# A change to a kernel

A Trainium2 kernel in raw Bass. Each change is traced through the code before it is run; then its result is given, and at the end why.

## The inputs

From the reference program:

~~~python
kernel_name = 'mk_metaformer_d1_conv_nchw256_r2_008c9d'
~~~

The reference program's inputs, by name, type and shape:

~~~text
x: float32 [4, 128, 32, 32]
L0_conv_qkv_cmp_w: float32 [128, 384]
L0_conv_qkv_cmp_b: float32 [384]
L0_conv_qkv_slc_w: float32 [128, 384]
L0_conv_qkv_slc_b: float32 [384]
L0_conv_cmpk_w1: float32 [2048, 256]
L0_conv_cmpk_b1: float32 [256]
L0_conv_cmpk_w2: float32 [256, 128]
L0_conv_cmpk_b2: float32 [128]
L0_conv_cmpv_w1: float32 [2048, 256]
L0_conv_cmpv_b1: float32 [256]
L0_conv_cmpv_w2: float32 [256, 128]
L0_conv_cmpv_b2: float32 [128]
L0_conv_pos_embed: float32 [1, 16, 128]
L0_conv_win_qkv_w: float32 [128, 384]
L0_conv_win_qkv_b: float32 [384]
L0_conv_win_proj_w: float32 [128, 128]
L0_conv_win_proj_b: float32 [128]
L0_conv_win_bias_table: float32 [169, 4]
L0_conv_proj_cmp_w: float32 [128, 128]
L0_conv_proj_cmp_b: float32 [128]
L0_conv_proj_slc_w: float32 [128, 128]
L0_conv_proj_slc_b: float32 [128]
L0_conv_gate_w1: float32 [128, 32]
L0_conv_gate_b1: float32 [32]
L0_conv_gate_w2: float32 [32, 3]
L0_conv_gate_b2: float32 [3]
L0_ffn_Wr: float32 [128, 8]
L0_ffn_br: float32 [8]
L0_ffn_ln_g: float32 [8, 128]
L0_ffn_ln_b: float32 [8, 128]
L0_ffn_W1: float32 [8, 128, 512]
L0_ffn_b1: float32 [8, 512]
L0_ffn_W2: float32 [8, 512, 128]
L0_ffn_b2: float32 [8, 128]
~~~

## The kernel

This version passes the check below. Parts that the changes do not touch are left out, as marked.

~~~python
import concourse.bass as bass
from concourse import mybir
import itertools
import math
from contextlib import ExitStack
F32 = mybir.dt.float32
U32 = mybir.dt.uint32
ALU = mybir.AluOpType
ACT = mybir.ActivationFunctionType
AX = mybir.AxisListType
B, C, H, W = 4, 128, 32, 32
N = H * W
NT = N // 128
HT = NT // 2
HEADS, HD = 4, 32
# ... lines 16 to 23 left out
WS = 7
GRID = 5
WTOK = WS * WS
# ... lines 27 to 31 left out
NWIN = GRID * GRID
NVW = (NWIN + 7) // 8
NPAIR = (NWIN + 1) // 2
NGRP = (NPAIR + 1) // 2
# ... lines 36 to 41 left out
NRING = 3
PSLOT = 6
O_LAG = 6
PW_LAG, OW_LAG = 2, 3
# ... lines 46 to 48 left out
WPARTS = [(0, 10), (10, 10), (20, 5)]
ROW = C + 2
SPLIT = 3
# ... lines 52 to 97 left out
def psum_plan():
# ... lines 99 to 119 left out
    for b in range(B):
# ... lines 121 to 134 left out
        for g in range(W_EARLY, NGRP + OW_LAG):
# ... lines 136 to 141 left out
            if 0 <= g - OW_LAG < NGRP:
                extra(f"OW{g - OW_LAG}@{b}")
            if g == SEL_STEP:
                put(2, f"sel@{b}")
        for t in range(NT + F_LAG):
# ... lines 147 to 171 left out
            if t == TAB_AT and b == SPLIT:
# ... lines 173 to 214 left out
def pair_rows(p):
    return 64 * (len(windows_of(p)) - 1) + WTOK
def group_shape(g):
    return HEADS * len(pairs_of(g)), pair_rows(2 * g)
def windows_of(p):
    return [w for w in (2 * p, 2 * p + 1) if w < NWIN]
def head_at(g, i, h):
    return ((h // 2 * len(pairs_of(g)) + i) * 2 + h % 2) * WTOK
def build(nc, x, wqkv_c, wqkv_s, wqkv_w, w1k, w1v, w2k, w2v, gate_w1, gate_w2, projs, wr, fw1, fw2, fb1,
          fgb, fb2, bias_tab, cols_d, rows_d, ident_d, bias_d, before_d, pad_d, xs_d, z_d, t_d, out):
    plan, fills = psum_plan()
    with ExitStack() as ctx:
        def sb(name, shape, dt=F32):
            return ctx.enter_context(nc.sbuf_tensor(name, shape, dt))
        def sem(name):
            return ctx.enter_context(nc.semaphore(name))
# ... lines 231 to 244 left out
        before = sb("before", [128, 128])
        ones = sb("ones", [128, 128])
        wbias = sb("wbias", [128, 2, 2, 2 * WTOK])
# ... lines 248 to 253 left out
        def col(name, p0=0, p1=128):
            return cols[p0:p1, COL[name]:COL[name] + 1]
# ... lines 256 to 260 left out
        xhatT = sb("xhatT", [128, H, W])
        xblk = sb("xblk", [128, NBLK, NPOS])
        xwin = sb("xwin", [128, NWIN, WPAD])
# ... lines 264 to 269 left out
        owT = sb("owT", [128, N])
# ... lines 271 to 277 left out
        r_vw = sb("r_vw", [128, NWIN * C])
        vw = r_vw[0:WTOK, :].rearrange("p (w c) -> p w c", w=NWIN)
        pos_rows = r_vw[:, 0:2 * C]
        b1k = sb("b1k", [128, 2])
        kbdw = sb("kbdw", [128, 2, NWIN * WTOK])
        kbd = sb("kbd", [128, 2, 256])
        qwT = sb("qwT", [128, NWIN * WTOK])
# ... lines 285 to 289 left out
        R = sb("R", [128, 6192])
        PT = R[:, 0:2 * HEADS * PSLOT * 128].rearrange("p (a h n) -> p a h n", a=2, h=HEADS)
# ... lines 292 to 296 left out
        WIN = 2 * HEADS * WTOK
# ... lines 298 to 305 left out
        wx_room = sb("wx_room", [128, WROOM * W1X])
        xrow_room = sb("xrow_room", [128, XROOM * ROW])
        g_cmp, g_win = wx_room[:, 0:N], wx_room[:, N:2 * N]
# ... lines 309 to 383 left out
        bank_full = [sem(f"bank_full{i}") for i in range(8)]
        bank_read = [sem(f"bank_read{i}") for i in range(8)]
        const_in, proj_in, wk_in, wv_in = sem("const_in"), sem("proj_in"), sem("wk_in"), sem("wv_in")
        w2_in, win_in, tail_in, ffn_in = sem("w2_in"), sem("win_in"), sem("tail_in"), sem("ffn_in")
        bias_in = sem("bias_in")
        x_in, out_done = sem("x_in"), [sem(f"out_done{i}") for i in range(2)]
        zeroed, bq_ready = sem("zeroed"), sem("bq_ready")
        var_ready, rstd_ready = sem("var_ready"), sem("rstd_ready")
        xhat_tok_ready, xblk_ready = sem("xhat_tok_ready"), sem("xblk_ready")
        xwin_ready = sem("xwin_ready")
        hk_ready = sem("hk_ready")
        gate_exp_ready, gates_ready, rzs_ready = sem("gate_exp_ready"), sem("gates_ready"), sem("rzs_ready")
        max_ready, prob_ready = sem("max_ready"), sem("prob_ready")
        wscore_half = sem("wscore_half")
        impcol_ready, sel_ready, xg_in = sem("impcol_ready"), sem("sel_ready"), sem("xg_in")
        xg_ready = sem("xg_ready")
# ... lines 400 to 405 stand in the diff
        t_ready, t_stored = sem("t_ready"), sem("t_stored")
        pay_ready, pay2_ready, scattered = sem("pay_ready"), sem("pay2_ready"), sem("scattered")
        dve_done = sem("dve_done")
        table_step, tail_ready, table_in = sem("table_step"), sem("tail_ready"), sem("table_in")
        tab_columns = sem("tab_columns")
        pad_in, t_in = sem("pad_in"), sem("t_in")
        xrow_in = [sem(f"xrow_in{i}") for i in range(XRING)]
        wx_ready = sem("wx_ready")
        y_out = [sem(f"y_out{i}") for i in range(XRING)]
        y_ready = sem("y_ready")
        zz_in = [[sem(f"zz_in{i}{j}") for j in range(2)] for i in range(2)]
        sum_half, sum_ready, dest_ready = sem("sum_half"), sem("sum_ready"), sem("dest_ready")
        def bank(name):
            k = plan[name][0]
            return ps[:, 512 * k:512 * k + 512]
        def filled(name):
            k, n = plan[name]
            return bank_full[k], n + 1
        def copied(name):
            k, n = plan[name]
            return bank_read[k], n + 2
        def full_sem(name):
            return bank_full[plan[name][0]]
        def read_sem(name):
            return bank_read[plan[name][0]]
        def two_banks(name):
            k = plan[name][0]
            return ps[:, 512 * k:512 * k + 1024].rearrange("p (a n) -> p a n", a=2)
# ... lines 434 to 439 stand in the diff
            return y_out[n % XRING], 16 * (n // XRING + 1)
        def last_of_batch(b):
            return b in (SPLIT - 1, B - 1)
        def wparts(dst, i):
            w0, nw = WPARTS[i]
            return dst[..., w0 * WTOK:(w0 + nw) * WTOK], nw * WTOK
        block = ctx.enter_context(nc.Block())
        @block.sync
        def _(sp):
# ... lines 449 to 455 left out
            for j in range(2):
                for i in range(2):
                    sp.dma_start(wbias[64 * j:64 * j + WTOK, :, i, :], bias_tab.rearrange("r (a n) -> r a n", a=2))\
# ... lines 459 to 469 left out
            sp.wait_ge(*filled("xt1@0"))
            sp.dma_start(x_sb[:, :], x[1, :, :]).then_inc(x_in, 16)
            for b in range(B):
                if b + 2 < B:
                    sp.wait_ge(*filled(f"xt1@{b + 1}"))
# ... lines 475 to 477 left out
                sp.nop(nofuse=True)
# ... lines 479 to 481 left out
                if b + 2 == B:
# ... lines 483 to 490 left out
                    sp.wait_ge(*filled(f"xt1@{b + 1}"))
# ... lines 492 to 500 left out
            def rows_written(q):
                if q:
                    sp.wait_ge(pad_in, 16 * (1 + E))
                sp.wait_ge(scattered, 16 * 2 * NT * (B if q else SPLIT))
# ... lines 505 to 511 left out
            def load_sums(b):
                done = NDONE if b < SPLIT else NALL
                for n in range(done - XRING, done):
                    sp.wait_ge(*row_stored(n))
                if b >= 2:
                    sp.wait_ge(*filled(f"out1@{b - 2}"))
# ... lines 518 to 524 left out
            sp.wait_ge(*filled(f"SW{NGRP - 1}@{B - 1}"))
            for n in range(NALL):
# ... lines 527 to 531 left out
                if n == STEP_OS + XRING:
                    sp.wait_ge(*filled(f"Os1@{B - 1}"))
# ... lines 534 to 541 left out
        def _(pool):
            gp = nc.gpsimd
            gp.memset(minus_half[:, :], -0.5)
            gp.memset(euler[:, :], math.e)
            gp.memset(ones[:, :], 1.0).then_inc(zeroed, 1)
            gp.memset(xwin[:, :, :], 0.0).then_inc(zeroed, 1)
            gp.memset(gw2_sb[:, :], 0.0).then_inc(zeroed, 1)
            gp.memset(wbias[:, :, :, :], 0.0).then_inc(zeroed, 1)
# ... lines 550 to 553 left out
            gp.memset(kbd[:, :, :], 0.0).then_inc(zeroed, 1)
            def inverse_root(k):
                pool.wait_ge(var_ready, k + 1)
                gp.tensor_tensor(rstd[:, :], vpe[:, :], minus_half[:, :], ALU.pow).then_inc(rstd_ready, 1)
            def second_inverse_root(k, b):
                inverse_root(k)
                pool.wait_ge(rstd_ready, k + 1)
                gp.tensor_tensor(var2[:, 0, :], rstd[:, :], mv[:, :, 1], ALU.mult).then_inc(rstd2_step, 1)
                pool.wait_ge(rstd2_step, 5 * b + 1)
                gp.tensor_tensor(var2[:, 1, :], var2[:, 0, :], rstd[:, :], ALU.mult).then_inc(rstd2_step, 1)
                pool.wait_ge(rstd2_step, 5 * b + 2)
                gp.tensor_scalar(var2[:, 0, :], var2[:, 1, :], EPS_T, None, ALU.add).then_inc(rstd2_step, 1)
                pool.wait_ge(rstd2_step, 5 * b + 3)
                gp.tensor_tensor(rstd2[:, :], var2[:, 0, :], minus_half[:, :], ALU.pow).then_inc(rstd2_step, 1)
                pool.wait_ge(rstd2_step, 5 * b + 4)
                gp.tensor_tensor(var2[:, 1, :], rstd2[:, :], rstd[:, :], ALU.mult).then_inc(rstd2_step, 1)
            def windows_of_image(h):
                pool.wait_ge(*copied(f"xh0@{h}"))
                pool.wait_ge(*copied(f"xh1@{h}"))
                if h > 0:
                    pool.wait_ge(*filled(f"vw{NVW - 1}@{h - 1}"))
                    pool.wait_ge(*filled(f"qw{len(WPARTS) - 1}@{h - 1}"))
                pool.nop(nofuse=True)
                for wr in range(GRID):
                    nr = min(WS, H - WS * wr)
                    for wc, nw in ((0, GRID - 1), (GRID - 1, 1)):
                        ncol = WS if wc == 0 else W - WS * wc
                        last = gp.tensor_copy(
                            xwin[:, GRID * wr + wc:GRID * wr + wc + nw, 0:WTOK].rearrange("p w (r c) -> p w r c", r=WS)[:, :, 0:nr, 0:ncol],
                            xhatT[:, WS * wr:WS * wr + nr, WS * wc:WS * wc + nw * ncol].rearrange("p r (w c) -> p w r c", w=nw))
                last.then_inc(xwin_ready, 1)
            def blocks_of_image(h):
# ... lines 586 to 588 left out
                for br in range(H // KS):
                    last = gp.tensor_copy(
# ... lines 591 to 593 left out
            def windows(b):
                for g in range(NGRP + 1):
                    if g < NGRP:
                        n, np_ = group_shape(g)
                        pool.wait_ge(wmax_ready, b * NGRP + g + 1)
                        v = tw[g % 3][0:np_, 0:n * WTOK].rearrange("p (a m) -> p a m", m=WTOK)
                        gp.tensor_tensor(v, v, nmw[0:np_, g % 3, 0:n].unsqueeze(2).to_broadcast([np_, n, WTOK]),
                                         ALU.add).then_inc(wsub_ready, 1)
                    if g >= 1:
                        n, np_ = group_shape(g - 1)
                        k = (g - 1) % 3
                        pool.wait_ge(wrz_ready, b * NGRP + g)
                        v = ew[k][0:np_, 0:n * WTOK].rearrange("p (a m) -> p a m", m=WTOK)
                        gp.tensor_tensor(v, v, rZw[0:np_, k, 0:n].unsqueeze(2).to_broadcast([np_, n, WTOK]),
                                         ALU.mult).then_inc(wprob_ready, 1)
                    if g in (3, 4):
                        pool.wait_ge(sel_ready, b + 1)
                        pool.nop(nofuse=True)
                        n = (NSEL - SEL_SP) // 2
                        for i in range(SEL_SP + n * (g - 3), SEL_SP + n * (g - 2)):
# ... lines 614 to 619 stand in the diff
                    if k:
                        pool.wait_ge(pay_ready, b + 1)
                    pool.nop(nofuse=True)
                gp.indirect_dma_start(xs_d, bass.IndirectOffsetOnAxis(pos[:, NT * k + t:NT * k + t + 1], 0),
                                      pay[:, k, t, :], None).then_inc(scattered, 16)
            def scatter_rows(b):
                sent = rows_ahead(b)
                for i in range((2 * NT - sent) // 2):
                    if b + 1 < SPLIT:
                        pool.wait_ge(max_ready, (b + 1) * 2 * NT + NT + i + 1)
                    for j in (sent + 2 * i, sent + 2 * i + 1):
                        scatter_row(b, j // NT, j % NT)
            def rows_ahead(b):
                return ROWS_EARLY if b == B - 2 else 0
            def expert_step(k):
                n = k - Y_LAG
                if not 0 <= n < NALL:
                    return
                pool.wait_ge(y_ready, n + 1)
                pool.nop(nofuse=True)
                gp.indirect_dma_start(z_d, bass.IndirectOffsetOnAxis(xrow(n)[:, C + 1:C + 2].bitcast(U32), 0),
                                      yrow(n), None).then_inc(y_out[n % XRING], 16)
            def second_pay(b):
                pool.wait_ge(xn_ready, 2 * b + 2)
                gp.tensor_copy(pay[:, 1, :, 0:C], pay[:, 0, :, 0:C]).then_inc(pay2_ready, 1)
            def second_weight(b):
                pool.wait_ge(ldif_ready, b + 1)
                gp.tensor_tensor(ldif[:, 1, :], euler[:, :], ldif[:, 0, :], ALU.pow).then_inc(lexp_ready, 1)
# ... lines 648 to 650 left out
            for b in range(B):
                h, prev = b + 1, b - 1
                if h < B:
                    inverse_root(2 * b + 1)
                if prev >= 0:
                    for j in range(rows_ahead(prev)):
                        scatter_row(prev, j // NT, j % NT)
                windows(b)
                if h < B:
                    windows_of_image(h)
# ... lines 661 to 666 stand in the diff
                expert_step(k)
            second_inverse_root(2 * B - 1, B - 1)
            for k in range(STEP_OS + 1, STEP_RK + 1):
                expert_step(k)
                if k == STEP_TT - 1:
                    second_pay(B - 1)
                if k == STEP_RT:
# ... lines 674 to 681 left out
        def _(act):
            sc = nc.scalar
            def copy_out(name, dst, src=None, bias=None, scale=1.0):
                act.wait_ge(*filled(name))
                src = bank(name) if src is None else src
                if bias is None:
                    ins = sc.activation(dst, src, ACT.Copy)
                else:
                    ins = sc.activation(dst, src, ACT.Identity, bias=bias, scale=scale)
                ins.then_inc(read_sem(name), 1)
# ... lines 692 to 695 left out
            def block_keys(h, i):
                copy_out(f"kc{i}@{h}", kcT[:, 16 * i:16 * i + 16, :].rearrange("p r c -> p (r c)"), bias=col("bk_c"))
            def block_values(h, i):
                copy_out(f"vc{i}@{h}", vcT[:, 16 * i:16 * i + 16, :].rearrange("p r c -> p (r c)"), bias=col("bv_c"))
            def queries(name, dst, i, which):
                copy_out(name, dst[:, 512 * i:512 * i + 512], bias=bq_scaled[:, which:which + 1], scale=SCALE)
            def router_input(b, i):
                copy_out(f"tt{i}@{b}", xtT[:, 512 * i:512 * i + 512])
            def window_queries(b, i):
                dst, n = wparts(qwT, i)
                copy_out(f"qw{i}@{b}", dst, bank(f"qw{i}@{b}")[:, 0:n], bias=col("bq_w"))
            def window_values(b, g):
                name = f"vw{g}@{b}"
                act.wait_ge(*filled(name))
                for j in range(2):
                    n = len(range(8 * g + j, min(8 * g + 8, NWIN), 2))
                    if n:
                        last = sc.activation(vw[:, 8 * g + j:min(8 * g + 8, NWIN):2, :],
                                             bank(name)[WPAD * j:WPAD * j + WTOK, 0:n * C].rearrange("p (w c) -> p w c", c=C), ACT.Copy)
                last.then_inc(read_sem(name), 1)
            def window_keys(h, i):
                name = f"kw{i}@{h}"
                act.wait_ge(*filled(name))
                for k, (mask, bias) in enumerate((("even", "bk_we"), ("odd", "bk_wo"))):
                    dst, n = wparts(kbdw[:, k, :], i)
                    last = sc.activation(dst, bank(name)[:, 0:n], ACT.Identity, bias=col(bias), scale=col(mask))
                last.then_inc(read_sem(name), 1)
            def key_blocks(h):
                name = f"k2@{h}"
                act.wait_ge(*filled(name))
                act.wait_ge(zeroed, 5)
                for k, (mask, bias) in enumerate((("even", "b2ke"), ("odd", "b2ko"))):
                    last = sc.activation(kbd[:, k, 0:NB], bank(name)[:, 0:NB], ACT.Identity, bias=col(bias), scale=col(mask))
                last.then_inc(read_sem(name), 1)
            def hidden_from_bank(name, dst, biases):
                act.wait_ge(*filled(name))
                for a in range(2):
                    last = sc.activation(dst[:, a, :], bank(name)[:, NB * a:NB * a + NB], ACT.Gelu, bias=biases[a])
                last.then_inc(read_sem(name), 1)
            def hidden_keys_in_place(h):
                act.wait_ge(*copied(f"mk@{h}"))
                for a in range(2):
                    last = sc.activation(hk[:, a, :], hk[:, a, :], ACT.Gelu, bias=b1k[:, a:a + 1])
                last.then_inc(hk_ready, 1)
            def gate_hidden(h):
                name = f"gh@{h}"
                act.wait_ge(*filled(name))
                sc.activation(gh[:, 0:QTOK], bank(name)[:, 0:QTOK], ACT.Gelu, bias=col("gate_b1")).then_inc(read_sem(name), 1)
            def gate_exp(h):
                act.wait_ge(*copied(f"gv@{h}"))
                sc.activation(ge[:, :, :], ge[:, :, :], ACT.Exp, scale=-1.0).then_inc(gate_exp_ready, 1)
            def exps(b, s, t, m):
                act.wait_ge(max_ready, b * 2 * NT + (NT if s == "s" else 0) + t + 1)
                for h in range(HEADS):
                    name = f"S{s}{t}{'ab'[h // 2]}@{b}"
                    total = Z[:, t % NRING, h:h + 1] if s == "c" else Zs[:, t, h:h + 1]
                    last = sc.activation(Pb[t % NRING][:, h, 0:m], bank(name)[:, (h % 2) * m:(h % 2) * m + m], ACT.Exp,
                                         bias=nmx[:, t % NRING, h:h + 1], accum_out=total)
                    if h % 2:
                        last.then_inc(read_sem(name), 1)
            def second_chunk(b, s, t, m1):
                name = f"T{s}{t}b@{b}"
                act.wait_ge(*filled(name))
                dst = PT[0:m1, 1, :, 128 * (t % PSLOT):128 * (t % PSLOT) + 128]
                src = bank(name)[0:m1, :].rearrange("p (h n) -> p h n", h=HEADS)
                if s == "c":
                    sc.activation(dst, src, ACT.Copy, accum_out=impacc[0:m1, 1, t:t + 1]).then_inc(read_sem(name), 1)
                else:
                    sc.activation(dst, src, ACT.Copy).then_inc(read_sem(name), 1)
            def second_pay(b):
                act.wait_ge(xn_ready, 2 * b + 2)
                sc.activation(pay[:, 1, :, 0:C], pay[:, 0, :, 0:C], ACT.Copy).then_inc(pay2_ready, 1)
            def second_weight(b):
                act.wait_ge(ldif_ready, b + 1)
                sc.activation(ldif[:, 1, :], ldif[:, 0, :], ACT.Exp).then_inc(lexp_ready, 1)
            def opening():
# ... lines 772 to 784 left out
                hidden_from_bank("mv@0", hv, [col(f"b1v{a}") for a in range(2)])
                key_blocks(0)
                gate_exp(0)
            def gates_by_channels(b, which, dst):
                for i in range(2):
                    copy_out(f"{which}{i}@{b}", dst[:, 512 * i:512 * i + 512])
# ... lines 791 to 795 left out
            def compressed_tiles(b):
                h, prev = b + 1, b - 1
                for t in range(NT + F_LAG):
# ... lines 799 to 837 left out
                            for i in range(2):
                                block_keys(h, i)
                        gates_by_rows(b)
                    if t == 9 and h < B:
                        for i in range(2):
                            block_values(h, i)
                    if t == 10:
# ... lines 845 to 850 stand in the diff
                    if g < NGRP:
                        n, np_ = group_shape(g)
                        act.wait_ge(wsub_ready, b * NGRP + g + 1)
                        sc.activation(ew[g % 3][0:np_, 0:n * WTOK], tw[g % 3][0:np_, 0:n * WTOK], ACT.Exp)\
                          .then_inc(wexp_ready, 1)
                    if 0 <= g - PW_LAG < NGRP:
                        for p in pairs_of(g - PW_LAG):
                            np_ = pair_rows(p)
                            name = f"PW{p}@{b}"
                            act.wait_ge(*filled(name))
# ... lines 861 to 866 stand in the diff
                h = b + 1
                for t in range(NT + F_LAG):
                    if t < NT:
                        exps(b, "s", t, 256)
                    if 0 <= t - C_LAG < NT:
                        second_chunk(b, "s", t - C_LAG, 128)
                    if t == T_LAG - 1:
# ... lines 874 to 876 left out
                    if t == NT and h < B:
                        hidden_keys_in_place(h)
                        hidden_from_bank(f"mv@{h}", hv, [col(f"b1v{a}") for a in range(2)])
                        gate_hidden(h)
                    if t == NT + 1:
                        selected_scales(b, 1)
                    if t == NT + 1 and h < B:
                        key_blocks(h)
                    if t == NT + 2 and h < B:
                        for i in range(2):
                            queries(f"qc{i}@{h}", qT, i, 0)
                    if t == STEP_AT - 1 and h == B:
                        act.wait_ge(ffn_in, 16 * (HC + 3))
                        act.wait_ge(*copied("tb0"))
                        for n in range(W_AHEAD):
                            expert_weights(n)
                    if t >= STEP_AT and h == B:
                        expert_step(t - STEP_AT)
            def expert_weights(n):
                if n == NTILE[0]:
                    act.wait_ge(*copied("tb1"))
                e = act.value_load(tab_i[0:1, 0, n:n + 1], min_val=0, max_val=E - 1)
                if n >= WRING:
                    act.wait_ge(*copied(f"fh{n - WRING + H_LAG}"))
                sc.activation(wx(n), fw_sb[:, bass.ds(e, 1), 0:W1X].rearrange("p a n -> p (a n)"), ACT.Copy)\
                  .then_inc(wx_ready, 1)
            def expert_step(k):
# ... lines 904 to 908 left out
                act.wait_ge(*filled(f"fh{k}"))
                if n >= 4:
                    act.wait_ge(*filled(f"fx{n - 4 + Y_LAG}"))
                for c in range(HC):
                    last = sc.activation(hT(n)[:, 128 * c:128 * c + 128], bank(f"fh{k}")[:, C * c:C * c + C], ACT.Gelu,
                                         bias=wx(n)[:, O_B1 + c:O_B1 + c + 1])
                last.then_inc(read_sem(f"fh{k}"), 1)
# ... lines 916 to 947 left out
        def _(dve):
# ... lines 949 to 957 left out
            ve.tensor_scalar(bq_scaled[:, :], cols[:, COL["bq_c"]:COL["bq_c"] + 2], SCALE, None, ALU.mult).then_inc(bq_ready, 1)
# ... lines 959 to 964 left out
            def row_sums(src, tiles=range(NT), started=None):
                for t in tiles:
                    last = ve.bn_stats(stats[:, t, :], src[:, t, :])
# ... lines 968 to 970 left out
            def row_variances(eps):
                dve.nop(nofuse=True)
# ... lines 973 to 976 left out
            def normalised(k, src, dst, ready):
                dve.wait_ge(rstd_ready, k + 1)
                for t in range(NT):
                    last = ve.tensor_scalar(dst[:, t, :], src[:, t, :], mv[:, t, 0:1], rstd[:, t:t + 1],
                                            ALU.subtract, ALU.mult)
                    if t % 4 == 3:
                        last.then_inc(ready, 1)
            def window_keys(h, i):
                name = f"kw{i}@{h}"
                dve.wait_ge(*filled(name))
                for k, mask in enumerate(("even", "odd")):
                    dst, n = wparts(kbdw[:, k, :], i)
                    last = ve.tensor_scalar(dst, bank(name)[:, 0:n], col("bk_w"), col(mask), ALU.add, ALU.mult)
                last.then_inc(read_sem(name), 1)
            def compressed_values_and_gates(h):
                name = f"gv@{h}"
                dve.wait_ge(*filled(name))
# ... lines 994 to 998 left out
                ve.tensor_tensor(v_sb[0:M1, 1, :], bank(name)[0:M1, C:2 * C], rows[0:M1, ROW_B2V:ROW_B2V + C],
                                 ALU.add).then_inc(read_sem(name), 1)
# ... lines 1001 to 1005 left out
            def selected_scales(b, i):
# ... lines 1007 to 1009 left out
                ve.tensor_tensor(z_by_token(i).rearrange("p (t h d) -> p t h d", t=HT, h=HEADS),
                                 rZs[:, q, :].unsqueeze(3).to_broadcast([128, HT, HEADS, HD]),
                                 gtok[:, q, 1:2].unsqueeze(3).to_broadcast([128, HT, HEADS, HD]), ALU.mult)\
                  .then_inc(rzs_ready, 1)
            def branch_output(b, s, i):
                name, scale = f"O{s}{i}@{b}", f"{'gc' if s == 'c' else 'zs'}{i}@{b}"
                dst, by = (ocT, g_cmp) if s == "c" else (osT, z_slc)
                dve.wait_ge(*copied(scale))
                dve.wait_ge(*filled(name))
                ve.tensor_tensor(dst[:, 512 * i:512 * i + 512], bank(name), by[:, 512 * i:512 * i + 512], ALU.mult)\
                  .then_inc(read_sem(name), 1)
            def maxima(b, s, t, m):
                dve.wait_ge(*filled(f"S{s}{t}a@{b}"))
                dve.wait_ge(*filled(f"S{s}{t}b@{b}"))
# ... lines 1024 to 1027 left out
            def divide(b, t):
                dve.wait_ge(*copied(f"Sc{t}b@{b}"))
                link(ve.reciprocal(rZ[:, t % NRING, :], Z[:, t % NRING, :]))
                for h in range(HEADS):
                    v = Pb[t % NRING][:, h, 0:NB]
                    last = ve.tensor_scalar(v, v, rZ[:, t % NRING, h:h + 1],
                                            None, ALU.mult)
                last.then_inc(prob_ready, 1)
            def first_chunk(b, s, t):
                name = f"T{s}{t}a@{b}"
                dve.wait_ge(*filled(name))
                dst = PT[:, 0, :, 128 * (t % PSLOT):128 * (t % PSLOT) + 128]
                src = bank(name).rearrange("p (h n) -> p h n", h=HEADS)
                if s == "c":
                    ve.tensor_scalar(dst, src, 1.0, None, ALU.mult, ALU.add,
                                     accum_out=impacc[:, 0, t:t + 1]).then_inc(read_sem(name), 1)
                else:
                    ve.tensor_copy(dst, src).then_inc(read_sem(name), 1)
            def window_scores(b, g):
                n, np_ = group_shape(g)
                k, m, half = g % 3, n * WTOK, n * WTOK // 2
                dve.wait_ge(*filled(f"SW{g}@{b}"))
                dve.wait_ge(wscore_half, b * NGRP + g + 1)
                ve.scalar_tensor_tensor(
# ... lines 1052 to 1054 left out
                    op0=ALU.mult, op1=ALU.add).then_inc(read_sem(f"SW{g}@{b}"), 1)
                dve.wait_ge(*copied(f"SW{g}@{b}"))
                ve.tensor_reduce(nmw[0:np_, k, 0:n], tw[k][0:np_, 0:m].rearrange("p (a m) -> p a m", m=WTOK),
                                 AX.X, ALU.max, negate=True).then_inc(wmax_ready, 1)
            def window_sums(b, g):
                n, np_ = group_shape(g)
                k = g % 3
                dve.wait_ge(wexp_ready, b * NGRP + g + 1)
                link(ve.tensor_reduce(Zw[0:np_, k, 0:n],
                                      ew[k][0:np_, 0:n * WTOK].rearrange("p (a m) -> p a m", m=WTOK),
                                      AX.X, ALU.add))
                ve.reciprocal(rZw[0:np_, k, 0:n], Zw[0:np_, k, 0:n]).then_inc(wrz_ready, 1)
            def window_outputs(b, q):
                name = f"OW{q}@{b}"
                dve.wait_ge(*filled(name))
                for w in range(4 * q, min(4 * q + 4, NWIN)):
                    r0, nr, c0, ncol = window(w)
                    last = ve.scalar_tensor_tensor(
                        out=owT[:, :].rearrange("p (r c) -> p r c", c=W)[:, r0:r0 + nr, c0:c0 + ncol],
                        in0=bank(name)[:, WTOK * (w % 4):WTOK * (w % 4) + WTOK]
                        .rearrange("p (r c) -> p r c", r=WS)[:, 0:nr, 0:ncol], scalar=col("bv_w"),
                        in1=g_win.rearrange("p (r c) -> p r c", c=W)[:, r0:r0 + nr, c0:c0 + ncol],
                        op0=ALU.add, op1=ALU.mult)
                last.then_inc(read_sem(name), 1)
            def top_blocks(b):
                name = f"imp@{b}"
                dve.wait_ge(*filled(name))
                ve.tensor_copy(imprun[0:1, 0, :], bank(name)[0:1, 0:NB]).then_inc(read_sem(name), 1)
                dve.wait_ge(*copied(name))
                dve.nop(nofuse=True)
                link(ve.max(top[0:1, 0:8], imprun[0:1, 0, :]))
                dve.nop(nofuse=True)
                ve.max_index(topi[0:1, 0:8], top[0:1, 0:8], imprun[0:1, 0, :])
                link(ve.match_replace(imprun[0:1, 1, :], top[0:1, 0:8], imprun[0:1, 0, :], -1.0))
                dve.nop(nofuse=True)
                link(ve.max(top[0:1, 8:16], imprun[0:1, 1, :]))
                dve.nop(nofuse=True)
                link(ve.max_index(topi[0:1, 8:16], top[0:1, 8:16], imprun[0:1, 1, :]))
                ve.tensor_scalar(topc[0:1, :], topi[0:1, :], float(NBLK - 1), None, ALU.min).then_inc(sel_ready, 1)
            def flip(b, half, bias):
                name = f"sel@{b}"
                dve.wait_ge(*filled(name))
                last = ve.tensor_scalar(kdup[:, :, :, :],
                                        bank(name)[:, NSEL * NPOS * half:NSEL * NPOS * (half + 1)]
                                        .rearrange("p (k s) -> p k s", s=NPOS)
                                        .unsqueeze(2).to_broadcast([128, NSEL, 2, NPOS]), col(bias), None, ALU.add)
                if half:
                    last.then_inc(read_sem(name), 1)
# ... lines 1103 to 1107 left out
                link(ve.tensor_scalar(khalf[:, :, :], kflip[:, :, 0, :], col("m0"), None, ALU.mult))
            def selected_keys(b):
                flip(b, 0, "bk_s")
                for h in range(HEADS):
                    p0, p1 = HD * h, HD * h + HD
                    last = ve.scalar_tensor_tensor(
                        out=kbd[p0:p1, h % 2, :].rearrange("p (k i) -> p k i", i=NPOS), in0=kflip[p0:p1, :, 1, :],
                        scalar=col("m1", p0, p1), in1=khalf[p0:p1, :, :], op0=ALU.mult, op1=ALU.add)
                last.then_inc(kbd_sel_ready, 1)
                dve.wait_ge(kbd_sel_ready, b + 1)
            def selected_values(b):
                flip(b, 1, "bv_s")
                ve.scalar_tensor_tensor(
                    out=vselT[:, :].rearrange("p (k i) -> p k i", i=NPOS), in0=kflip[:, :, 1, :],
                    scalar=col("m1"), in1=khalf[:, :, :], op0=ALU.mult, op1=ALU.add).then_inc(vselT_ready, 1)
            def image_half(b, j):
# ... lines 1124 to 1126 left out
                dve.wait_ge(*filled(name))
                ve.tensor_tensor(t_tok[:, q, :].rearrange("p t c -> p (t c)"), bank(name),
                                 x_tok[b % 2][:, q, :].rearrange("p t c -> p (t c)"), ALU.add)\
                  .then_inc(read_sem(name), 1)
                dve.wait_ge(*copied(name))
                row_sums(t_tok, range(HT * j, HT * j + HT), t_ready if j and b + 1 < B else None)
            def router_logits(b):
                name = f"rt@{b}"
                dve.wait_ge(*filled(name))
                ve.tensor_tensor(lg[:, :, :], bank(name)[:, 0:NT * E].rearrange("p (t e) -> p t e", e=E),
                                 std2[:, :].unsqueeze(2).to_broadcast([128, NT, E]), ALU.mult)\
                  .then_inc(read_sem(name), 1)
# ... lines 1139 to 1141 left out
            def router_maxima(b):
                dve.wait_ge(*copied(f"rt@{b}"))
                dve.nop(nofuse=True)
# ... lines 1145 to 1148 left out
            def router_choices(b):
                dve.nop(nofuse=True)
# ... lines 1151 to 1160 left out
            def router_weights(b):
# ... lines 1162 to 1164 left out
                link(ve.tensor_tensor(wtop[:, 1, :], wtop[:, 0, :], ldif[:, 1, :], ALU.mult))
# ... lines 1166 to 1169 left out
            def ranks(b):
                name = f"rk@{b}"
                dve.wait_ge(*filled(name))
                last = ve.tensor_tensor(rkb[:, :, :], bank(name)[:, 0:NT * E].rearrange("p (t e) -> p t e", e=E),
                                        rows[:, ROW_BASE:ROW_BASE + E].unsqueeze(1).to_broadcast([128, NT, E]), ALU.add)
                if last_of_batch(b):
                    last = ve.tensor_copy(cnt[:, int(b >= SPLIT), :], bank(name)[:, NT * E:NT * E + E])
                last.then_inc(read_sem(name), 1)
# ... lines 1178 to 1182 left out
            def rows_of_picks(b):
                dve.wait_ge(*copied(f"rk@{b}"))
                for i in range(2):
                    last = ve.tensor_tensor(oneh[:, i, :, :], oneh[:, i, :, :], rkb[:, :, :], ALU.mult)
# ... lines 1187 to 1189 left out
            def payload(b):
# ... lines 1191 to 1193 left out
                for t in range(NT):
                    last = ve.tensor_scalar(pay[:, 0, t, 0:C], t_tok[:, t, :], mv[:, t, 0:1], var2[:, 1, t:t + 1],
                                            ALU.subtract, ALU.mult)
# ... lines 1197 to 1199 left out
            def opening():
# ... lines 1201 to 1205 left out
                for i in range(2):
                    name = f"vc{i}@0"
                    dve.wait_ge(*filled(name))
                    ve.tensor_scalar(vcT[:, 16 * i:16 * i + 16, :].rearrange("p r c -> p (r c)"), bank(name),
                                     col("bv_c"), None, ALU.add).then_inc(read_sem(name), 1)
                window_keys(0, 0)
                window_keys(0, 2)
                dve.wait_ge(*filled("pb"))
                ve.tensor_copy(pos_rows, bank("pb")[:, 0:2 * C]).then_inc(read_sem("pb"), 1)
                dve.wait_ge(*filled("pc"))
                ve.tensor_tensor(b1k[:, :], bank("pc")[:, 0:2], cols[:, COL["b1k0"]:COL["b1k0"] + 2], ALU.add)\
                  .then_inc(read_sem("pc"), 1)
                compressed_values_and_gates(0)
                gates(0)
            def compressed_tiles(b):
                h, prev = b + 1, b - 1
                for t in range(NT + F_LAG):
# ... lines 1223 to 1243 left out
                    if t == 5 and h < B:
                        if prev >= 0:
                            dve.wait_ge(*filled(f"xh1@{b}"))
# ... lines 1247 to 1262 left out
            def window_stage(b):
# ... lines 1264 to 1270 left out
                for g in range(W_EARLY, NGRP + OW_LAG):
                    if g == SEL_STEP + 1:
                        selected_keys(b)
                    if g == SEL_STEP + 2:
                        selected_values(b)
                    if g < NGRP:
                        window_scores(b, g)
                    if g <= NGRP:
                        window_sums(b, g - 1)
                    if 0 <= g - OW_LAG < NGRP:
# ... lines 1281 to 1287 stand in the diff
                        maxima(b, "s", t, 256)
                    if 0 <= t - C_LAG < NT:
                        first_chunk(b, "s", t - C_LAG)
                    if t == HT + 1:
                        selected_scales(b, 0)
                    if t == O_LAG + 1:
                        branch_output(b, "s", 0)
# ... lines 1295 to 1298 left out
                    if b == SPLIT:
# ... lines 1300 to 1332 left out
            def running_sums(stages):
                n = 2 ** stages
                for i, (k0, k1) in enumerate(((0, 1), (1, 2), (2, 1), (1, 2))[0:stages]):
                    src, dst = run[k0], run[k1]
                    step(ve.tensor_tensor(dst[:, E:E + n], src[:, E:E + n], src[:, E - 2 ** i:E - 2 ** i + n], ALU.add))
            def list_columns(q, first_row):
                m = NTILE[q]
                if q:
                    dve.wait_ge(*filled("tb0"))
                ve.tensor_scalar(tab[0:m, 0:1], tabf[0:m, 0:1], float(E - 1), None, ALU.min)
                ve.tensor_tensor(tab[0:m, 1:2], first_row, col("j128", 0, m), ALU.add).then_inc(tab_columns, 1)
            def first_list():
                m = NTILE[0]
                step(ve.tensor_scalar(past[0:m, 0, 0:E], run[1][0:m, E:2 * E], col("j", 0, m), None, ALU.is_le))
                step(ve.tensor_scalar(past[0:m, 1, 0:E], run[0][0:m, E:2 * E], -128.0, float(CAP), ALU.mult, ALU.add))
                step(ve.tensor_tensor(past[0:m, 1, 0:E], past[0:m, 1, 0:E], past[0:m, 0, 0:E], ALU.mult))
# ... lines 1349 to 1353 left out
            def second_list_parts():
# ... lines 1355 to 1358 left out
                step(ve.scalar_tensor_tensor(out=jump[:, :], in0=jump[:, :], scalar=128.0,
                                             in1=rows[:, ROW_JUMP:ROW_JUMP + 2 * E], op0=ALU.mult, op1=ALU.add))
            def second_list():
                m = NTILE[1]
                step(ve.tensor_scalar(past[0:m, 0, :], run[2][0:m, E:3 * E], col("j", 0, m), None, ALU.is_le))
                ve.tensor_tensor(past[0:m, 1, :], past[0:m, 0, :], rows[0:m, ROW_NEXT:ROW_NEXT + 2 * E], ALU.mult)
                step(ve.tensor_tensor(past[0:m, 2, :], past[0:m, 0, :], jump[0:m, :], ALU.mult))
                step(ve.tensor_reduce(tabf[0:m, :], past[0:m, 1:3, :], AX.X, ALU.add))
                step(ve.scalar_tensor_tensor(out=tabf[0:m, 1:2], in0=marks[0:m, 0:1], scalar=128.0,
                                             in1=tabf[0:m, 1:2], op0=ALU.mult, op1=ALU.add))
                list_columns(1, tabf[0:m, 1:2])
            def table_rows(q):
                m, at_ = NTILE[q], NTILE[0] * q
                dve.wait_ge(*filled(f"tb{q}"))
                ve.tensor_copy(tab_i[:, :, at_:at_ + m],
                               bank(f"tb{q}")[0:1, 0:256].rearrange("p (k j) -> p k j", k=2)[:, :, 0:m])\
                  .then_inc(read_sem(f"tb{q}"), 1)
                dve.wait_ge(*copied(f"tb{q}"))
            def expert_step(k):
                name, n = f"fx{k}", k - Y_LAG
                dve.wait_ge(*filled(name))
# ... lines 1380 to 1383 left out
                if k < NALL:
                    dve.wait_ge(wx_ready, k + 1)
                    if k >= 4:
                        dve.wait_ge(*filled(f"fh{k - 4 + H_LAG}"))
                    last = ve.tensor_scalar(xe[:, k % 4, :], bank(name)[:, C:2 * C], wx(k)[:, O_G:O_G + 1],
                                            wx(k)[:, O_LB:O_LB + 1], ALU.mult, ALU.add)
                last.then_inc(read_sem(name), 1)
                if 0 <= n + 1 < NALL:
                    expert_of[n + 1] = dve.value_load(tab_i[0:1, 0, n + 1:n + 2], min_val=0, max_val=E - 1)
                if 0 <= n < NALL:
# ... lines 1394 to 1396 left out
                    ve.tensor_scalar(yrow(n), yb[:, n % 2, :], xrow(n)[:, C:C + 1], None, ALU.mult)\
# ... lines 1398 to 1460 left out
        def _(pe):
# ... lines 1462 to 1468 left out
            def transposes(name, srcs, k, m):
                claim(name)
                for j, src in enumerate(srcs):
                    last = tr(bank(name)[0:m, k * j:k * j + k], src, ident[0:k, 0:k])
# ... lines 1473 to 1493 left out
            def gate_hidden(h):
                name = f"gh@{h}"
                claim(name)
                for q in range(NQ):
                    last = mm(bank(name)[GH * q:GH * q + GH, 0:QTOK], gw1_sb[:, :], xhatT[:, QTOK // W * q:QTOK // W * (q + 1), :],
                              start=True, stop=True)
                last.then_inc(full_sem(name), 1)
            def window_projection(b, name, k, i):
                w0, nw = WPARTS[i]
                project(f"{name}{i}@{b}", qkvw_sb[:, C * k:C * k + C], xwin[:, w0:w0 + nw, 0:WTOK], nw * WTOK)
            def window_values(b, g):
                name = f"vw{g}@{b}"
                claim(name)
                for i, w in enumerate(range(8 * g, min(8 * g + 8, NWIN), 2)):
                    nw = min(2, NWIN - w)
                    last = mm(bank(name)[0:WPAD * nw, C * i:C * i + C], xwin[:, w:w + nw, :].rearrange("p w m -> p (w m)"),
                              qkvw_sb[:, 2 * C:3 * C], start=True, stop=True)
                last.then_inc(full_sem(name), 1)
            def key_layer(h, steps_):
                for step in steps_:
                    a, s = divmod(step, NPOS)
# ... lines 1515 to 1518 left out
                    r, c = divmod(s, KS)
# ... lines 1520 to 1524 left out
            def value_layer(h, steps_):
                for step in steps_:
                    a, s = divmod(step, NPOS)
# ... lines 1528 to 1531 left out
                    r, c = divmod(s, KS)
# ... lines 1533 to 1547 left out
            def compressed_values_and_gates(h):
# ... lines 1549 to 1551 left out
                pe.nop(nofuse=True)
# ... lines 1553 to 1557 left out
                pe.nop(nofuse=True)
# ... lines 1559 to 1571 left out
            def first_scores(h):
                pe.wait_ge(*copied(f"qc1@{h}"))
                pe.wait_ge(*copied(f"k2@{h}"))
                pe.nop(nofuse=True)
# ... lines 1576 to 1597 left out
            def window_scores(b, g):
# ... lines 1599 to 1602 left out
                for i, p in enumerate(pairs_of(g)):
                    for j, w in enumerate(windows_of(p)):
                        for k in range(2):
                            p0 = 64 * k
                            last = mm(scores_of[64 * j:64 * j + WTOK, k, 2 * WTOK * i:2 * WTOK * (i + 1)],
                                      qwT[p0:p0 + 64, WTOK * w:WTOK * w + WTOK],
                                      kbdw[p0:p0 + 64, :, WTOK * w:WTOK * w + WTOK], start=True, stop=True)
                            if i == len(pairs_of(g)) - 1 and j == len(windows_of(p)) - 1:
                                last.then_inc(wscore_half if k else full_sem(f"SW{g}@{b}"), 1)
            def window_turns(b, q):
                pe.wait_ge(wprob_ready, b * NGRP + q + 1)
                for i, p in enumerate(pairs_of(q)):
# ... lines 1615 to 1617 left out
                    pe.nop(nofuse=True)
                    for h in range(HEADS):
                        o = head_at(q, i, h)
                        last = tr(bank(name)[0:WTOK, 128 * h:128 * h + np_],
                                  ew[q % 3][0:np_, o:o + WTOK], ident[0:np_, 0:np_])
                    last.then_inc(full_sem(name), 1)
            def window_outputs(b, q):
                name = f"OW{q}@{b}"
                claim(name)
                for i, p in enumerate(pairs_of(q)):
                    pe.wait_ge(*copied(f"PW{p}@{b}"))
                    pe.nop(nofuse=True)
                    for j, w in enumerate(windows_of(p)):
                        for h in range(HEADS):
                            last = mm(bank(name)[HD * h:HD * h + HD, WTOK * (w % 4):WTOK * (w % 4) + WTOK],
                                      vw[:, w, HD * h:HD * h + HD], ptw[0:WTOK, p % 4, h, 64 * j:64 * j + WTOK],
                                      start=True, stop=True)
                last.then_inc(full_sem(name), 1)
# ... lines 1636 to 1639 left out
            def gates_by_rows(b):
                transposes(f"gb@{b}", [gtok[:, HT * j:HT * j + HT, :].rearrange("p t g -> p (t g)") for j in range(2)], 128, 3 * HT)
            def selected_scales(b, i):
                pe.wait_ge(rzs_ready, 2 * b + i + 1)
                transposes(f"zs{i}@{b}", [z_by_token(i)[:, C * t:C * t + C] for t in range(HT)], 128, 128)
            def two_branches_by_tokens(b, j):
                if j == 0:
# ... lines 1647 to 1652 stand in the diff
                for t in range(HT):
                    for i, src in ((0, ocT), (2, owT)):
                        mm(bank(f"pj{j}@{b}")[:, C * t:C * t + C], src[:, 128 * (HT * j + t):128 * (HT * j + t) + 128],
                           proj_sb[:, i, :], start=False, stop=False)
            def third_branch_by_tokens(b, j):
                pe.wait_ge(*copied(f"Os{j}@{b}"))
                for t in range(HT):
# ... lines 1660 to 1666 left out
            def router_logits(b):
# ... lines 1668 to 1671 left out
                pe.nop(nofuse=True)
# ... lines 1673 to 1686 left out
            def opening():
# ... lines 1688 to 1709 left out
                for a in range(2):
                    last = mm(bank("pc")[:, a:a + 1], pos_rows[:, C * a:C * a + C], col("quads"),
# ... lines 1712 to 1720 left out
            def compressed_tiles(b):
                h, prev = b + 1, b - 1
                for t in range(NT + F_LAG):
# ... lines 1724 to 1770 left out
                    if t == 10:
                        window_values(b, 2)
                        window_values(b, 3)
                        gates_by_channels(b, "gw", 2)
                    if t >= NT + 1:
                        if t == NT + 1:
# ... lines 1777 to 1779 left out
                            pe.nop(nofuse=True)
                        window_scores(b, t - NT - 1)
            def window_stage(b):
# ... lines 1783 to 1792 left out
                for g in range(W_EARLY, NGRP + OW_LAG):
                    if g < NGRP:
                        window_scores(b, g)
                    if g == NGRP + 1:
                        for i in range(2):
                            pe.wait_ge(*copied(f"qs{i}@{b}"))
                        pe.nop(nofuse=True)
# ... lines 1800 to 1803 left out
                    if 0 <= g - PW_LAG < NGRP:
                        window_turns(b, g - PW_LAG)
                    if 0 <= g - OW_LAG < NGRP:
                        if g == OW_LAG:
                            pe.wait_ge(*copied(f"vw{NVW - 1}@{b}"))
                        window_outputs(b, g - OW_LAG)
# ... lines 1810 to 1819 left out
            def selected_tiles(b):
                h = b + 1
                for t in range(NT + F_LAG):
# ... lines 1823 to 1831 left out
                    if t == O_LAG + 1:
                        pe.wait_ge(*copied(f"vt@{b}"))
                        pe.nop(nofuse=True)
# ... lines 1835 to 1848 left out
                    if t == TAB_AT and b == SPLIT:
# ... lines 1850 to 1928 left out
def kernel(**inputs):
# ... lines 1930 to 1941 left out
    for s, k in (("c", "cmp"), ("s", "slc"), ("w", "win")):
        bias = p[f"qkv_{k}_b" if s != "w" else "win_qkv_b"]
# ... lines 1944 to 2010 left out
~~~

## The check

Each version is built for the chip and then run in the instruction-level simulator with its race detector on. The run must end, and the outputs must be finite and agree with the reference within bounds. A version can fail by a data race, a semaphore race, a deadlock, NaN or inf, wrong values, a read of memory that it has not written, or a refusal by the build. The simulator fills memory that was never written with NaN and refuses most reads of bytes that still belong to an earlier tile.

## Change 1, to the kernel above

~~~diff
--- before.py
+++ after.py
@@ -400,6 +400,7 @@
         kbd_sel_ready, vselT_ready = sem("kbd_sel_ready"), sem("vselT_ready")
         wmax_ready, wsub_ready, wexp_ready = sem("wmax_ready"), sem("wsub_ready"), sem("wexp_ready")
         wrz_ready, wprob_ready = sem("wrz_ready"), sem("wprob_ready")
+        last_windows = sem("last_windows")
         xn_ready = sem("xn_ready")
         rstd2_step = sem("rstd2_step")
         ldif_ready, lexp_ready, picks_ready = sem("ldif_ready"), sem("lexp_ready"), sem("picks_ready")
@@ -434,6 +435,20 @@
         def window(w):
             r, c = divmod(w, GRID)
             return WS * r, min(WS, H - WS * r), WS * c, min(WS, W - WS * c)
+        def window_pieces(q):
+            pieces = []
+            for w in range(4 * q, min(4 * q + 4, NWIN)):
+                r, c = divmod(w, GRID)
+                if pieces and c and c < GRID - 1 and pieces[-1][0] + pieces[-1][1] == w:
+                    pieces[-1][1] += 1
+                else:
+                    pieces.append([w, 1])
+            return pieces
+        def window_piece(name, w, nw):
+            r0, nr, c0, ncol = window(w)
+            src = bank(name)[:, WTOK * (w % 4):WTOK * (w % 4 + nw)].rearrange("p (w r c) -> p w r c", w=nw, r=WS)[:, :, 0:nr, 0:ncol]
+            dst = owT[:, :].rearrange("p (r c) -> p r c", c=W)[:, r0:r0 + nr, c0:c0 + nw * ncol].rearrange("p r (w c) -> p w r c", w=nw)
+            return src, dst
         def row_loaded(n):
             return xrow_in[n % XRING], 16 * (n // XRING + 1)
         def row_stored(n):
@@ -614,6 +629,12 @@
                             idx = pool.value_load(topc[0:1, i:i + 1], min_val=0, max_val=NBLK - 1)
                             last = gp.tensor_copy(xg[:, i, :], xblk[:, bass.ds(idx, 1), :].rearrange("p a s -> p (a s)"))
                         last.then_inc(xg_ready, 1)
+            def last_window_gates(b):
+                pool.wait_ge(*copied(f"OW{NGRP - 1}@{b}"))
+                for i in range(2):
+                    pool.wait_ge(*copied(f"gw{i}@{b}"))
+                pool.nop(nofuse=True)
+                gp.tensor_tensor(owT[:, :], owT[:, :], g_win, ALU.mult).then_inc(last_windows, 1)
             def scatter_row(b, k, t):
                 if t == 0:
                     pool.wait_ge(pay2_ready if k else pay_ready, b + 1)
@@ -661,6 +682,8 @@
                     blocks_of_image(h)
                 if prev >= 0:
                     scatter_rows(prev)
+                if h == B:
+                    last_window_gates(b)
                 if h < B:
                     second_inverse_root(2 * b + 2, b)
             for k in range(STEP_OS + 1):
@@ -845,6 +868,13 @@
                         window_values(b, 2)
                         window_values(b, 3)
                         gates_by_channels(b, "gw", g_win)
+            def last_window_outputs(b, q):
+                name = f"OW{q}@{b}"
+                act.wait_ge(*filled(name))
+                for w, nw in window_pieces(q):
+                    src, dst = window_piece(name, w, nw)
+                    last = sc.activation(dst, src, ACT.Identity, bias=col("bv_w"))
+                last.then_inc(read_sem(name), 1)
             def window_stage(b):
                 h = b + 1
                 for g in range(NGRP + OW_LAG):
@@ -861,6 +891,8 @@
                             sc.activation(ptw[0:WTOK, p % 4, :, 0:np_],
                                           bank(name)[0:WTOK, :].rearrange("p (h n) -> p h n", h=HEADS)[:, :, 0:np_],
                                           ACT.Copy).then_inc(read_sem(name), 1)
+                    if h == B and 0 <= g - OW_LAG < NGRP:
+                        last_window_outputs(b, g - OW_LAG)
                 if h < B:
                     copy_out(f"mk@{h}", hk[:, :, :].rearrange("p a m -> p (a m)"), bank(f"mk@{h}")[:, 0:2 * NB])
             def selected_tiles(b):
@@ -1281,7 +1313,8 @@
                         if g == OW_LAG:
                             for i in range(2):
                                 dve.wait_ge(*copied(f"gw{i}@{b}"))
-                        window_outputs(b, g - OW_LAG)
+                        if b < B - 1:
+                            window_outputs(b, g - OW_LAG)
             def selected_tiles(b):
                 for t in range(NT + F_LAG):
                     if t < NT:
@@ -1647,6 +1680,8 @@
                     pe.wait_ge(*copied(f"gb@{b}"))
                 pe.wait_ge(*copied(f"Oc{j}@{b}"))
                 pe.wait_ge(*copied(f"OW{NGRP - 1}@{b}"))
+                if b == B - 1:
+                    pe.wait_ge(last_windows, 1)
                 claim(f"pj{j}@{b}")
                 pe.nop(nofuse=True)
                 mm(bank(f"pj{j}@{b}"), gT[:, j, :], bias_sb[:, :], start=True, stop=False)
~~~

### Trace

1. The hunks in order:
 - A new semaphore `last_windows`.
 - `window_pieces` and `window_piece`: views of an OW bank and of `owT`.
 - Pool `last_window_gates(b)`: waits on OW6 and gw, then multiplies `owT` by `g_win` in place.
 - Its call when `h == B`, after `scatter_rows(prev)`.
 - ACT `last_window_outputs`: OW bank plus `bv_w` into `owT`, then `read_sem`.
 - Its call in ACT's window stage when `h == B`.
 - DVE `window_outputs` runs only for `b < B - 1`.
 - PE waits `last_windows >= 1` in `two_branches_by_tokens` for b=3.

2. Pieces. GRID=5, NWIN=25, NPAIR=13, NGRP=7.
 - q=0 has w=0..3 with c=0,1,2,3. The test `c and c < GRID - 1` merges 1, 2 and 3, giving [0,4]. The source is columns 0:196, viewed as 4×7×7. The destination is rows 0:7, columns 0:28, split into 4×7.
 - q=1 has w=4 (c=4), 5 (c=0), 6 and 7, giving [4,1], [5,3]. For w=4, ncol=4, source columns 0:49 are cut to 7×4 and the destination columns are 28:32. For [5,3], `w % 4`=1, so the source is 49:196 and the destination is rows 7:14, columns 0:21.
 - q=3 has w=12..15: 12 begins [12,2] (c=2,3), then [14,1] (c=4) and [15,1] (c=0).
 - q=6 has w=24: nr=4, ncol=4, rows 28:32, columns 28:32.
 All 25 windows cover the 32×32 tokens. Source and destination have the same w, r, c order, so shapes agree.

3. Operands. ACT reads PSUM and writes fp32 SBUF, with a `[128,1]` bias as in other calls. Pool's three operands (`owT`, `owT`, `g_win`) are all SBUF, so the Trainium skill's ban on GpSimd touching PSUM is respected. The arithmetic is (bank + bv_w) then times the gate, as DVE computed with `op0=ALU.add, op1=ALU.mult`. Values stay the same.

4. Does the bank count still hold? DVE used to give one increment of `read_sem(OWq@3)`; ACT now gives one after its last piece. `copied` thresholds are unchanged. ACT writes all seven groups in queue order, and the FIFO order that the Trainium skill gives for ScalarE makes the OW6 count cover OW0..OW5. Pool's wait on `copied("OW6@3")` therefore covers all of `owT`.

5. Can ACT overwrite `owT` while PE still reads batch 2? ACT waits for `filled("OW0@3")`. The printed calls to `window_outputs` lie in batch 3's window stage; the calls that read batch 2 are left out, though DVE's old write hung on the same fill. MATMULs complete in program order, so any batch-2 reads issued earlier are finished.

6. Could the move to ACT make a cycle?
 - ACT step g does exp(g), PW(g-2), OW(g-3). PE step g does SW(g), turns(g-2), outputs(g-3).
 - At g=3: ACT needs `wsub` for 3 (from SW3), then PW2 and PW3 (turns 1), then OW0, all issued by PE by the end of its step 3.
 - At g=9: ACT needs only OW6, which PE issues in its last step.
 - Pool needs `wmax`, `wrz`, `sel_ready` and `pay_ready`, then OW6. Its `scatter_rows(2)` takes no `max_ready` wait, because 3 < SPLIT is false.
 - PE's wait on `last_windows` comes after OW6 is filled.
 No printed wait points back.

7. What waits leave DVE? `filled(OW0..OW6@3)` go. DVE's first write into `PT`, in `first_chunk(3,"s",0)`, still waits on `filled("Ts0a@3")`. That fill needs ACT's selected exps, which ACT runs after OW6; DVE thus still follows the OW6 matmuls.

8. PE's read of `owT` at b=3 waits for `last_windows`, which is incremented once, by Pool's multiply. The wait to 1 has one producer, so no semaphore race and no read of ungated values.

9. Who next writes `g_win`? `g_cmp, g_win = wx_room[:, 0:N], wx_room[:, N:2 * N]`, and `wx_room` is `WROOM * W1X` wide, the room for expert weights. ACT fills slots with `sc.activation(wx(n), fw_sb[...])`, beginning at `t == STEP_AT - 1` when `h == B`. `wx` is defined in left-out lines, but the room's name and size tie it to these bytes.

10. Which line held that overwrite back? ACT waits on `ffn_in` and `copied("tb0")`. DVE gives `tb0`'s copy in `table_rows(0)`, after its window stage. Before the change DVE was also the engine reading `g_win` for OW, so this wait covered the last read. After it, Pool is the last reader, behind `windows(3)` and up to 16 row scatters of batch 2. Neither ACT wait names `last_windows`.

11. Does another chain carry Pool's read to ACT? Only PE waits on `last_windows`. If PE ran `two_branches_by_tokens(3, 0)` before filling `tb0`, or before a T bank that ACT consumed earlier, ACT would follow. Those calls and TAB_AT, STEP_AT are left out. Pool's scatters precede its multiply on the queue, so `scattered` does not order it. `ffn_in` is a load and says nothing of Pool's multiply. The printed lines contain no edge from `last_window_gates` to `expert_weights`.

12. How close is it? `tb0` describes batches 0..2 only, so it has no data need for batch 3's projection. The projection pairs with `Os0`, which DVE makes at t=O_LAG+1=7. An expert phase that begins near the end of the selected tiles can start on either side of it.

13. Ranking. Geometry, values, counts and deadlock close. The open place is Pool's read of `g_win` against ACT's write of `wx(n)` in `wx_room`, whose old protection went through DVE. The forecast is a data race there, held with limited confidence because a left-out PE order might supply the missing edge.

Verdict before the run: it fails with a data race (chance of passing: 48 in 100).

### Result

The version failed with a data race.

~~~text
RaceCondition: Single-core race (core 0)
WRITE(wx_room) without proper synchronization with prior op READ(wx_room) which is Pool instruction #248, but this WRITE is only synchronized with Pool instructions through #231.
Prior Instruction I-2851 :  PL TensorTensor out=[dt.float32@owT_set:[[1024, 128], [1, 1024]]] in=[dt.float32@owT_set:[[1024, 128], [1, 1024]], dt.float32@wx_room_set+1024:[[2072, 128], [1, 1024]]] op=AluOpType.mult  update:S[last_windows]++1
Current Instruction I-4269 : ACT Activation out=[dt.float32@wx_room_set+518:[[2072, 128], [1, 518]]] in=[dt.float32@w1_sb_set:R[Activation_tmp_4267][[8240, 128], [1, 518]], 0, 1, 0] func=ActivationFunctionType.Copy  update:S[wx_ready]++1
~~~

## Trying a fix

Steps 9 to 11 found it. The READ is Pool #248, the `g_win` multiply; the WRITE is I-4269, the ACT copy at 518:1036 of `wx_room`, crossing `g_win`'s start at 1024. ACT knows Pool only through #231, so it must wait for `last_windows` before its first expert weights.

~~~diff
--- before.py
+++ after.py
@@ -919,4 +919,5 @@
                             queries(f"qc{i}@{h}", qT, i, 0)
                     if t == STEP_AT - 1 and h == B:
+                        act.wait_ge(last_windows, 1)
                         act.wait_ge(ffn_in, 16 * (HC + 3))
                         act.wait_ge(*copied("tb0"))
~~~

The multiply's own increment releases ACT, so every later write of `wx_room` on ACT's in-order queue follows Pool's read. The semaphore rises once, and PE already waits for that same count. Pool's multiply needs gw, OW6 and the batch 2 scatters, all likely supplied before this ACT step, so a cycle is unlikely. The remaining risk is a second overlap, through a left-out alias of `owT` or another user of `wx_room`. Chance of passing: 86 in 100.

The patched version passed the check.

The pass confirms that the wait removes the race; the patched version was not run on a chip. It cures the fault: the multiply's own increment precedes ACT's `expert_weights` copies. Given up is any overlap of ACT's first weight copies with that multiply; a copy into columns 0:518 is held too, though it does not touch `g_win`, so the wait stands a little earlier than the bytes require. The gating stays on Pool and the bias on ACT. That the batch 2 scatters are supplied in time rested on left-out lines; the run ended, so no cycle arose.

## Why change 1 failed

In the kernel before the change DVE read `g_win` in `window_outputs`, ahead of its selected-tile `maxima`, and ACT's `exps` wait on `max_ready` after that; the increment in `maxima` stands in left-out lines. Moving the read to Pool left that chain on the wrong engine.

The deciding rule, that a write must be ordered after another engine's read, comes from the message. The Trainium skill's big-picture page calls unsynchronised access by independent engines a real hazard, so a chip could gate with weights.

The trace in hindsight. The forecast was right. Steps 9 to 11 decided it: the same buffer, the lost DVE protection, no printed edge from Pool to ACT.

Step 5 is false in "The printed calls to `window_outputs` lie in batch 3's window stage": PE's call stands in `window_stage(b)`, for every batch.

Step 6's list of Pool's needs omits `pay2_ready` and the two `gw` waits.

Step 9 tied `wx(n)` to `wx_room` by name and size, which the message confirms. Steps 5, 7, 10, 11 and 12 leaned on left-out lines, step 10 for the call of `table_rows(0)`. The failing run settles the doubt in step 11: no hidden PE order covered the read.

To carry over. When the last read of a buffer moves to another engine, find who next overwrites those bytes under any alias, and check that the writer's waits, directly or through other engines, cover the new reader as well as any reads left on the old one.
